# First full version: scan attention, layer norm, routed top-2 expert FFN with split fp16 weights and indirect gather/scatter, final layer norm

A Trainium2 kernel in raw Bass, reviewed for correctness before it was run.

## The reference

~~~python
import numpy as np
import jax
import jax.numpy as jnp
def _softmax(x, axis=-1):
    return jax.nn.softmax(x, axis=axis)
def _gelu(x):
    return jax.nn.gelu(x, approximate=True)
def _silu(x):
    return jax.nn.silu(x)
def _sigmoid(x):
    return jax.nn.sigmoid(x)
def _layernorm(x, axis=-1, eps=1e-05):
    m = jnp.mean(x, axis=axis, keepdims=True)
    v = jnp.var(x, axis=axis, keepdims=True)
    return (x - m) / jnp.sqrt(v + eps)
def _scatter_add(tgt, idx, src, axis=0):
    return tgt.at[idx].add(src)
def _segment_sum(src, seg, n):
    return jax.ops.segment_sum(src, seg, n)
kernel_name = 'mk_seq_postln_d1_jaxref_r4_8f288c'
def setup_inputs(seed: int=0):
    np.random.seed(seed)
    _w = jnp.asarray
    def _L0_attn_setup():
        import jax, jax.numpy as jnp
        import numpy as np
        B, T, D = (8, 1024, 256)
        def _ssm_scan(a_bc, bx):
            def combine(e1, e2):
                a1, u1 = e1
                a2, u2 = e2
                return (a1 * a2, a2 * u1 + u2)
            _, y = jax.lax.associative_scan(combine, (a_bc, bx), axis=1)
            return y
        key = jax.random.key(seed)
        k_x, k_a, k_b, k_w, k_bo = jax.random.split(key, 5)
        x = jax.random.normal(k_x, (B, T, D), dtype=jnp.float32)
        a = jax.random.normal(k_a, (D,), dtype=jnp.float32) * 0.5
        b = jax.random.normal(k_b, (D,), dtype=jnp.float32)
        w_out = jax.random.normal(k_w, (D, D), dtype=jnp.float32) * (1.0 / np.sqrt(D))
        b_out = jax.random.normal(k_bo, (D,), dtype=jnp.float32) * 0.01
        return {'x': x, 'a': a, 'b': b, 'w_out': w_out, 'b_out': b_out}
    _L0_attn_in = _L0_attn_setup()
    def _L0_ffn_setup():
        import jax, jax.numpy as jnp
        import numpy as np
        N_EXPERTS = 8
        TOP_K = 2
        key = jax.random.key(seed)
        k1, k2, k3, k4 = jax.random.split(key, 4)
        B, T, C, H, E = (2, 512, 256, 1024, N_EXPERTS)
        x = jax.random.normal(k1, (B, T, C), dtype=jnp.float32)
        router_w = jax.random.normal(k2, (E, C), dtype=jnp.float32) * 0.02
        w1 = jax.random.normal(k3, (E, C, H), dtype=jnp.float32) * (1.0 / np.sqrt(C))
        w2 = jax.random.normal(k4, (E, H, C), dtype=jnp.float32) * (1.0 / np.sqrt(H))
        return {'x': x, 'router_w': router_w, 'w1': w1, 'w2': w2}
    _L0_ffn_in = _L0_ffn_setup()
    _d = {'L0_attn_x': _L0_attn_in['x'], 'L0_attn_a': _L0_attn_in['a'], 'L0_attn_b': _L0_attn_in['b'], 'L0_attn_w_out': _L0_attn_in['w_out'], 'L0_attn_b_out': _L0_attn_in['b_out'], 'L0_ffn_router_w': _L0_ffn_in['router_w'], 'L0_ffn_w1': _L0_ffn_in['w1'], 'L0_ffn_w2': _L0_ffn_in['w2']}
    _x0 = _d['L0_attn_x']
    _d['L0_attn_x'] = jax.random.normal(jax.random.fold_in(jax.random.key(seed), 1), (8, 512, 256), dtype=_x0.dtype)
    del _x0
    return _d
def reference(L0_attn_x, L0_attn_a, L0_attn_b, L0_attn_w_out, L0_attn_b_out, L0_ffn_router_w, L0_ffn_w1, L0_ffn_w2):
    def _L0_attn_ref(x, a, b, w_out, b_out):
        import jax, jax.numpy as jnp
        import numpy as np
        B, T, D = (8, 1024, 256)
        def _ssm_scan(a_bc, bx):
            def combine(e1, e2):
                a1, u1 = e1
                a2, u2 = e2
                return (a1 * a2, a2 * u1 + u2)
            _, y = jax.lax.associative_scan(combine, (a_bc, bx), axis=1)
            return y
        ah = jnp.tanh(a)
        bx = b * x
        a_bc = jnp.broadcast_to(ah, x.shape)
        y = _ssm_scan(a_bc, bx)
        return jnp.einsum('btd,ed->bte', y, w_out) + b_out
    def _L0_ffn_ref(x, router_w, w1, w2):
        import jax, jax.numpy as jnp
        import numpy as np
        N_EXPERTS = 8
        TOP_K = 2
        B, T, C = x.shape
        E = N_EXPERTS
        xf = x.reshape(-1, C)
        logits = jnp.einsum('nc,ec->ne', xf, router_w)
        probs = jax.nn.softmax(logits, axis=-1)
        top_w, top_i = jax.lax.top_k(probs, TOP_K)
        top_w = top_w / jnp.sum(top_w, axis=-1, keepdims=True)
        comb = jnp.einsum('nk,nke->ne', top_w, jax.nn.one_hot(top_i, E, dtype=xf.dtype))
        h = jax.nn.gelu(jnp.einsum('nc,ech->enh', xf, w1), approximate=False)
        y = jnp.einsum('enh,ehc->enc', h, w2)
        out = jnp.einsum('ne,enc->nc', comb, y)
        return out.reshape(B, T, C)
    x = L0_attn_x
    x = _layernorm(x + _L0_attn_ref(x, L0_attn_a, L0_attn_b, L0_attn_w_out, L0_attn_b_out), axis=-1)
    x = _layernorm(x + _L0_ffn_ref(x, L0_ffn_router_w, L0_ffn_w1, L0_ffn_w2), axis=-1)
    return x
_drawn_inputs = setup_inputs
def setup_inputs(seed=0):
    import zlib
    import numpy as np
    out = dict(_drawn_inputs(seed))
    spreads = {}
    factors = {}
    for name, (base, spread) in spreads.items():
        noise = np.random.default_rng([zlib.crc32(name.encode()), seed]).standard_normal(out[name].shape)
        drawn = base * np.exp(spread * noise) if base else spread * noise
        out[name] = jnp.asarray(drawn.astype(out[name].dtype))
    for name, factor in factors.items():
        out[name] = (out[name] * factor).astype(out[name].dtype)
    return out
~~~

## The kernel

A first version; none has passed the check yet.

The kernel runs the whole layer on five hand-synchronised engines, software-pipelined by `skewed`. It scans and projects 256-token chunks, normalises them at a scale of 2048, and routes each token to two of eight experts. Routed tokens are packed into at most 71 tiles of 128 and gathered by row. They go through each tile's expert with high and low fp16 parts to keep close to fp32 accuracy, and results are scattered back by (choice, token). A last pass combines, normalises and stores. The converted weights overwrite the fp32 weights one slot behind them.

~~~python
from contextlib import ExitStack
import concourse.bass as bass
from concourse import mybir
F32 = mybir.dt.float32
F16 = mybir.dt.float16
BF16 = mybir.dt.bfloat16
I32 = mybir.dt.int32
U32 = mybir.dt.uint32
ALU = mybir.AluOpType
ACT = mybir.ActivationFunctionType
AX = mybir.AxisListType
P = 128
EPS = 1e-5
XS = 2048.0
S_TOP = 16384.0
def later(c):
    return not isinstance(c, int) or c >= 2
def skewed(eng, n, stages):
    deepest = max(lag for lag, _ in stages)
    lo = deepest + 2 + (deepest % 2)
    hi = n - (n - lo) % 2
    def straight(steps):
        for s in steps:
            for lag, stage in stages:
                if 0 <= s - lag < n:
                    stage(s - lag, (s - lag) % 2, (s - lag) // 2)
    straight(range(lo))
    with eng.Fori(lo // 2, hi // 2) as i:
        for v in range(2):
            for lag, stage in stages:
                stage(i * 2 + (v - lag), (v - lag) % 2, i + (v - lag) // 2)
    straight(range(hi, n + deepest))
def build(nc, x, a, b, w_out, b_out, router_w, w1, w2, out, xh_rows, xs_rows, y_rows):
    B, S, D = x.shape
    E, _, H = w1.shape
    N = B * S
    NT = N // P
    DC = D // P
    HC = H // P
    K = 2
    CT = 2
    CH = CT * P
    NCH = N // CH
    NJ = (K * N - E) // P + E
    WE = DC * H
    assert S == 2 * CH and WE == HC * D and DC == 2 and NT * E <= 512
    x_c = x.rearrange("b (h k p) d -> (b h) p k d", h=2, p=P)
    out_c = out.rearrange("b (h k p) d -> (b h) p k d", h=2, p=P)
    xh_c = xh_rows.rearrange("(c k p) n -> c p k n", k=CT, p=P)
    xs_c = xs_rows.rearrange("(c k p) n -> c p k n", k=CT, p=P)
    y_c = y_rows.rearrange("(s c k p) n -> s c p k n", s=K, k=CT, p=P)
    w_c = [w1.rearrange("e (c p) h -> e p c h", p=P), w2.rearrange("e (c p) n -> e p c n", p=P)]
    with ExitStack() as ctx:
        def sb(name, shape, dt):
            return ctx.enter_context(nc.sbuf_tensor(name, shape, dt))
        def sem(name):
            return ctx.enter_context(nc.semaphore(name))
        def pair(name):
            return [sem(f"{name}{u}") for u in range(2)]
        bank = [ctx.enter_context(nc.psum_tensor(f"bank{i}", [P, 512], F32)) for i in range(8)]
        wbuf = [sb(f"wbuf{m}", [P, E + 1, WE], F32) for m in range(2)]
        spare = [w[:, 0, :] for w in wbuf]
        wpart = [w[:, :, :].rearrange("p e n -> p (e n)").bitcast(F16) for w in wbuf]
        def w16(m, e, off, n):
            return wpart[m][:, bass.ds(e * (2 * WE) + off, n)]
        ident = sb("ident", [P, P], F32)
        ident16 = sb("ident16", [P, P], F16)
        before16 = sb("before16", [P, P], F16)
        ones16 = sb("ones16", [P, P], F16)
        rev = sb("rev", [P, NT, E], F32)
        iota_r = sb("iota_r", [P, P], F32)
        keep = sb("keep", [P, E, NT], F32)
        tile_k = sb("tile_k", [P, E, NT], F32)
        code = sb("code", [P, NT], F32)
        iota_j = sb("iota_j", [P, NJ, E], F32)
        zero_e = sb("zero_e", [P, E], F32)
        one_e = sb("one_e", [P, E], F32)
        ab = sb("ab", [P, 2, DC], F32)
        th = sb("th", [P, DC], F32)
        decay = spare[1][:, 0:512].rearrange("p (c n) -> p c n", c=DC)
        bout = spare[1][:, 512:1024].rearrange("p (c n) -> p c n", c=CT)
        woT = spare[1][:, 1024:1536].rearrange("p (c n) -> p c n", c=DC)
        wo = spare[0][:, 0:512].rearrange("p (c n) -> p c n", c=DC)
        rw = spare[0][0:E, 512:512 + D]
        ones_ch = spare[0][:, 768:768 + CH]
        rwT = sb("rwT", [P, DC, E], F32)
        def ring(name, shape, dt):
            return [sb(f"{name}{u}", shape, dt) for u in range(2)]
        xin = ring("xin", [P, CT, D], F32)
        xpb = ring("xpb", [P, CT, D], F32)
        ybx = ring("ybx", [P, 2, DC, CH], F32)
        y = [v[:, 0] for v in ybx]
        bx = [v[:, 1] for v in ybx]
        res = ring("res", [P, CT, D], F32)
        xs = ring("xs", [P, CT, D], F32)
        xhl = ring("xhl", [P, CT, 2 * D], F16)
        xsT = ring("xsT", [P, DC * CH], F32)
        stats = ring("stats", [P, CT, 6], F32)
        mv = ring("mv", [P, CT, 2], F32)
        std = ring("std", [P, CT], F32)
        rstd = ring("rstd", [P, CT], F32)
        shift = ring("shift", [P, CT], F32)
        eps1 = sb("eps1", [P, 1], F32)
        eps2 = sb("eps2", [P, 1], F32)
        junk = spare[0][:, 1024:2048].bitcast(BF16)
        sq = sb("sq", [P, 2, E], F32)
        sqm = sb("sqm", [P, 2], F32)
        sqa = sb("sqa", [P, 2], F32)
        top = sb("top", [P, 2], F32)
        pow2 = sb("pow2", [P, 2], F32)
        ipow2 = sb("ipow2", [P, 2], F32)
        ws = sb("ws", [P, 2], F32)
        hs = sb("hs", [P, 1], F32)
        unz = sb("unz", [P, 1], F32)
        uny = sb("uny", [P, 1], F32)
        def rt(name, shape=(P, NT, E), dt=F32):
            return sb(name, list(shape), dt)
        lg, ex, pr = rt("lg"), rt("ex"), rt("pr")
        eq, oh1, oh2 = rt("eq"), rt("oh1"), rt("oh2")
        mx, sm, rs = rt("mx", (P, NT)), rt("sm", (P, NT)), rt("rs", (P, NT))
        p1, p2, k1 = rt("p1", (P, NT)), rt("p2", (P, NT)), rt("k1", (P, NT))
        wab = rt("wab", (P, K, NT))
        both = rt("both", (P, E, NT), F16)
        ptot, incl, slot = rt("ptot", (P, E, NT)), rt("incl", (P, E, NT)), rt("slot", (P, E, NT))
        cnt, nt, endt, base = rt("cnt", (P, E)), rt("nt", (P, E)), rt("endt", (P, E)), rt("base", (P, E))
        sl = rt("sl", (P, K, NT))
        sli, slr_i, slj_i = (rt(n, (P, K, NT), I32) for n in ("sli", "slr_i", "slj_i"))
        slr, slj = rt("slr", (P, K, NT)), rt("slj", (P, K, NT))
        past = rt("past", (1, NJ, E))
        expf = rt("expf", (1, NJ))
        expert = rt("expert", (1, NJ + 1), I32)
        row1h = [rt(f"row1h{i}", (P, P), F16) for i in range(4)]
        col1h = [rt(f"col1h{i}", (P, NJ), F16) for i in range(4)]
        v0, vs, va, vneg, vk = (rt(n, (P, NJ)) for n in ("v0", "vs", "va", "vneg", "vk"))
        tok = rt("tok", (P, NJ))
        src = rt("src", (P, NJ), U32)
        dst = rt("dst", (P, NJ), U32)
        isrc = ring("isrc", [P, 1], U32)
        idst = ring("idst", [P, 1], U32)
        xg = [v[:, 0] for v in xhl]
        xgT = [v[:, 1] for v in xhl]
        g = [v[:, :, :, :].rearrange("p s c n -> p (s c n)") for v in ybx]
        hh = [v[:, :].bitcast(F16) for v in xsT]
        hl = [v[:, :, :].rearrange("p k d -> p (k d)").bitcast(F16) for v in xpb]
        ys = [v[:, 0] for v in res]
        xf, yf0, yf1, rf, of = bx, xpb, xin, res, xs
        yf = [yf0, yf1]
        small_loaded = sem("small_loaded")
        consts_made = sem("consts_made")
        iota_made = sem("iota_made")
        th_ready = sem("th_ready")
        decay_ready = sem("decay_ready")
        param_T = sem("param_T")
        param_ready = sem("param_ready")
        x_loaded = pair("x_loaded")
        xT_done = sem("xT_done")
        bx_done = sem("bx_done")
        scan_done = sem("scan_done")
        proj_done = sem("proj_done")
        xpb_done = sem("xpb_done")
        add_done = sem("add_done")
        stat_done = sem("stat_done")
        mv_done = sem("mv_done")
        std_done = sem("std_done")
        rstd_done = sem("rstd_done")
        norm_done = sem("norm_done")
        hi_done = sem("hi_done")
        lo_done = sem("lo_done")
        xh_stored = pair("xh_stored")
        xs_stored = pair("xs_stored")
        t2_done = sem("t2_done")
        xsT_done = sem("xsT_done")
        logit_done = sem("logit_done")
        w_loaded = pair("w_loaded")
        sq_done = sem("sq_done")
        sqa_done = sem("sqa_done")
        top_done = sem("top_done")
        scales_ready = sem("scales_ready")
        whi_done = sem("whi_done")
        w_ready = sem("w_ready")
        dve_step = sem("dve_step")
        ex_in = sem("ex_in")
        ex_out = sem("ex_out")
        both_ready = sem("both_ready")
        rank_done = sem("rank_done")
        onehot_ready = sem("onehot_ready")
        onehot_used = sem("onehot_used")
        place_done = sem("place_done")
        route_ready = sem("route_ready")
        isrc_ready = sem("isrc_ready")
        idst_ready = sem("idst_ready")
        xg_loaded = pair("xg_loaded")
        xgT_done = sem("xgT_done")
        xgT_ready = sem("xgT_ready")
        up_done = sem("up_done")
        gelu_done = sem("gelu_done")
        hh_done = sem("hh_done")
        h_ready = sem("h_ready")
        down_done = sem("down_done")
        ys_ready = sem("ys_ready")
        y_stored = pair("y_stored")
        f_loaded = pair("f_loaded")
        f_half = sem("f_half")
        f_sum = sem("f_sum")
        f_stat = sem("f_stat")
        f_mv = sem("f_mv")
        f_std = sem("f_std")
        f_rstd = sem("f_rstd")
        f_out = sem("f_out")
        f_stored = pair("f_stored")
        def apart(eng, semaphore, value):
            eng.wait_ge(semaphore, value)
            eng.sem_inc(passed, 1)
        passed = sem("passed")
        block = ctx.enter_context(nc.Block())
        @block.sync
        def _(sp):
            def load_x(c, u, half):
                if later(c):
                    sp.wait_ge(xT_done, c - 1)
                    sp.wait_ge(xpb_done, c - 1)
                sp.dma_start(xin[u][:, :, :], x_c[bass.ds(c, 1)].rearrange("a p k d -> (a p) k d")
                             ).then_inc(x_loaded[u], 16)
            def store_x(c, u, half):
                sp.wait_ge(norm_done, c + 1)
                sp.dma_start(xs_c[bass.ds(c, 1)].rearrange("a p k n -> (a p) k n"), xs[u][:, :, :]
                             ).then_inc(xs_stored[u], 16)
                sp.wait_ge(hi_done, c + 1)
                sp.wait_ge(lo_done, c + 1)
                sp.dma_start(xh_c[bass.ds(c, 1)].rearrange("a p k n -> (a p) k n"), xhl[u][:, :, :]
                             ).then_inc(xh_stored[u], 16)
            for c in range(2):
                load_x(c, c, 0)
            with nc.allow_non_contiguous_dma(reason="two vectors, one element a partition"):
                sp.dma_start(ab[:, 0, :], a.rearrange("(c p) -> p c", p=P)).then_inc(small_loaded, 16)
                sp.dma_start(ab[:, 1, :], b.rearrange("(c p) -> p c", p=P)).then_inc(small_loaded, 16)
            sp.dma_start(wo[:, :, :], w_out.rearrange("(c p) d -> p c d", p=P)).then_inc(small_loaded, 16)
            sp.dma_start(rw[:, :], router_w).then_inc(small_loaded, 16)
            for k in range(CT):
                sp.dma_start(bout[:, k, :], b_out.partition_broadcast(P)).then_inc(small_loaded, 16)
            skewed(sp, NCH - 2, [(0, lambda c, u, half: load_x(c + 2, u, half + 1)),
                                 (2, store_x)])
            for c in range(NCH - 2, NCH):
                store_x(c, c % 2, c // 2)
            def load_f(c, u, half):
                if later(c):
                    sp.wait_ge(f_sum, CT * (c - 1))
                sp.dma_start(xf[u][:, :, :], xs_c[bass.ds(c, 1)].rearrange("a p k n -> (a p) k n")
                             ).then_inc(f_loaded[u], 16)
                for s in range(K):
                    sp.dma_start(yf[s][u][:, :, :],
                                 y_c[s, bass.ds(c, 1)].rearrange("a p k n -> (a p) k n")
                                 ).then_inc(f_loaded[u], 16)
            def store_f(c, u, half):
                sp.wait_ge(f_out, CT * (c + 1))
                sp.dma_start(out_c[bass.ds(c, 1)].rearrange("a p k d -> (a p) k d"), of[u][:, :, :]
                             ).then_inc(f_stored[u], 16)
            for u in range(2):
                sp.wait_ge(xs_stored[u], 16 * (NCH // 2))
                sp.wait_ge(y_stored[u], 16 * ((NJ + 1 - u) // 2))
            skewed(sp, NCH, [(0, load_f), (2, store_f)])
            for u in range(2):
                sp.wait_ge(f_stored[u], 16 * (NCH // 2))
        @block.gpsimd
        def _(pool):
            made = [0]
            def fill(ins):
                made[0] += 1
                ins.then_inc(iota_made, 1)
                pool.wait_ge(iota_made, made[0])
            nc.gpsimd.memset(ones_ch[:, :], 1.0)
            nc.gpsimd.memset(eps1[:, :], EPS / XS ** 2)
            nc.gpsimd.memset(eps2[:, :], EPS * XS ** 2)
            fill(nc.gpsimd.memset(ident[:, :], 0.0))
            fill(nc.gpsimd.affine_select(out=ident[:, :], in_=ident[:, :], compare_op=ALU.not_equal, fill=1.0,
                                         base=0, pattern=[[-1, P]], channel_multiplier=1))
            nc.gpsimd.tensor_copy(ident16[:, :], ident[:, :]).then_inc(consts_made, 1)
            def residual(c, u, half):
                pool.wait_ge(x_loaded[u], 16 * (half + 1))
                if later(c):
                    pool.wait_ge(add_done, c - 1)
                nc.gpsimd.tensor_tensor(xpb[u][:, :, :], xin[u][:, :, :], bout[:, :, :], ALU.add
                                        ).then_inc(xpb_done, 1)
            def low_part(c, u, half):
                pool.wait_ge(hi_done, c + 1)
                nc.gpsimd.tensor_tensor(xhl[u][:, :, D:2 * D], xs[u][:, :, :], xhl[u][:, :, 0:D], ALU.subtract
                                        ).then_inc(lo_done, 1)
            pool.wait_ge(small_loaded, 16 * 6)
            skewed(pool, NCH, [(0, residual), (3, low_part)])
            fill(nc.gpsimd.memset(ones16[:, :], 1.0))
            nc.gpsimd.affine_select(out=before16[:, :], in_=ones16[:, :], compare_op=ALU.is_gt, fill=0.0,
                                    base=0, pattern=[[1, P]], channel_multiplier=-1)
            nc.gpsimd.iota(rev[:, :, :], pattern=[[0, NT], [-1, E]], base=E, channel_multiplier=0,
                           allow_small_or_imprecise_dtypes=True)
            nc.gpsimd.iota(iota_r[:, :], pattern=[[1, P]], base=0, channel_multiplier=0,
                           allow_small_or_imprecise_dtypes=True)
            nc.gpsimd.iota(tile_k[:, :, :], pattern=[[0, E], [P, NT]], base=0, channel_multiplier=0,
                           allow_small_or_imprecise_dtypes=True)
            nc.gpsimd.iota(iota_j[:, :, :], pattern=[[1, NJ], [0, E]], base=0, channel_multiplier=0,
                           allow_small_or_imprecise_dtypes=True)
            nc.gpsimd.iota(code[:, 0:NT // 2], pattern=[[P, NT // 2]], base=1, channel_multiplier=1,
                           allow_small_or_imprecise_dtypes=True)
            nc.gpsimd.iota(code[:, NT // 2:NT], pattern=[[-P, NT // 2]], base=-1, channel_multiplier=-1,
                           allow_small_or_imprecise_dtypes=True)
            nc.gpsimd.memset(keep[:, :, 1:NT], 1.0)
            nc.gpsimd.memset(keep[:, :, 0:1], 0.0)
            nc.gpsimd.memset(one_e[:, :], 1.0)
            nc.gpsimd.memset(zero_e[:, :], 0.0).then_inc(consts_made, 1)
            pool.wait_ge(sqa_done, 1)
            nc.gpsimd.partition_all_reduce(sqa[:, :], sqm[:, :], P, bass.bass_isa.ReduceOp.max
                                           ).then_inc(sqa_done, 1)
            def gather(j, u, half):
                if later(j):
                    apart(pool, xg_loaded[u], 16 * half)
                nc.gpsimd.tensor_copy(isrc[u][:, :], src[:, bass.ds(j, 1)]).then_inc(isrc_ready, 1)
                pool.wait_ge(isrc_ready, j + 1)
                if later(j):
                    apart(pool, xgT_done, j - 1)
                nc.gpsimd.indirect_dma_start(
                    out=xg[u][:, :], out_offset=None, in_=xh_rows,
                    in_offset=bass.IndirectOffsetOnAxis(ap=isrc[u][:, 0:1], axis=0)).then_inc(xg_loaded[u], 16)
            def scatter(j, u, half):
                if later(j):
                    apart(pool, y_stored[u], 16 * half)
                nc.gpsimd.tensor_copy(idst[u][:, :], dst[:, bass.ds(j, 1)]).then_inc(idst_ready, 1)
                pool.wait_ge(idst_ready, j + 1)
                apart(pool, ys_ready, j + 1)
                nc.gpsimd.indirect_dma_start(
                    out=y_rows, out_offset=bass.IndirectOffsetOnAxis(ap=idst[u][:, 0:1], axis=0),
                    in_=ys[u][:, :], in_offset=None, bounds_check=K * N - 1, oob_is_err=False
                    ).then_inc(y_stored[u], 16)
            for u in range(2):
                pool.wait_ge(xh_stored[u], 16 * (NCH // 2))
            pool.wait_ge(route_ready, 1)
            skewed(pool, NJ, [(0, gather), (3, scatter)])
        @block.tensor
        def _(pe):
            def transpose_x(c, u, half):
                pe.wait_ge(x_loaded[u], 16 * (half + 1))
                if later(c):
                    pe.wait_ge(bx_done, c - 1)
                for dc in range(DC):
                    for k in range(CT):
                        last = pe.transpose(bank[u][:, dc * CH + k * P:dc * CH + (k + 1) * P],
                                            xin[u][:, k, dc * P:(dc + 1) * P], ident[:, :])
                last.then_inc(xT_done, 1)
            def project(c, u, half):
                pe.wait_ge(scan_done, c + 1)
                if later(c):
                    pe.wait_ge(add_done, c - 1)
                for k in range(CT):
                    for dc in range(DC):
                        last = pe.matmul(bank[2 + u][:, k * D:(k + 1) * D], y[u][:, dc, k * P:(k + 1) * P],
                                         woT[:, dc, :], start=(dc == 0), stop=(dc == DC - 1))
                last.then_inc(proj_done, 1)
            def transpose_xs(c, u, half):
                pe.wait_ge(norm_done, c + 1)
                if later(c):
                    pe.wait_ge(xsT_done, c - 1)
                for dc in range(DC):
                    for k in range(CT):
                        last = pe.transpose(bank[4 + u][:, dc * CH + k * P:dc * CH + (k + 1) * P],
                                            xs[u][:, k, dc * P:(dc + 1) * P], ident[:, :])
                last.then_inc(t2_done, 1)
            def logits(c, u, half):
                pe.wait_ge(xsT_done, c + 1)
                for k in range(CT):
                    for dc in range(DC):
                        last = pe.matmul(bank[6][:, bass.ds((c * CT + k) * E, E)],
                                         xsT[u][:, dc * CH + k * P:dc * CH + (k + 1) * P],
                                         rwT[:, dc, :], start=(dc == 0), stop=(dc == DC - 1))
                last.then_inc(logit_done, 1)
            pe.wait_ge(consts_made, 1)
            pe.wait_ge(small_loaded, 16 * 6)
            for dc in range(DC):
                for ec in range(DC):
                    pe.transpose(bank[7][:, dc * D + ec * P:dc * D + (ec + 1) * P],
                                 wo[:, ec, dc * P:(dc + 1) * P], ident[:, :])
                last = pe.transpose(bank[6][:, dc * E:(dc + 1) * E], rw[:, dc * P:(dc + 1) * P],
                                    ident[0:E, 0:E])
            last.then_inc(param_T, 1)
            pe.wait_ge(param_ready, 1)
            skewed(pe, NCH, [(0, transpose_x), (2, project), (4, transpose_xs), (5, logits)])
            pe.wait_ge(both_ready, 1)
            pe.wait_ge(consts_made, 2)
            both_v = both[:, :, :].rearrange("p e t -> p (e t)")
            pe.matmul(bank[5][:, 0:E * NT], before16[:, :], both_v, start=True, stop=True)
            pe.matmul(bank[4][:, 0:E * NT], ones16[:, :], both_v, start=True, stop=True).then_inc(rank_done, 1)
            for t in range(NT):
                for k in range(K):
                    n = t * K + k
                    pe.wait_ge(onehot_ready, n + 1)
                    pe.matmul(bank[k][:, 0:NJ], row1h[n % 4][:, :], col1h[n % 4][:, :],
                              start=(t == 0), stop=(t == NT - 1)).then_inc(onehot_used, 1)
            def transpose_g(j, u, half):
                pe.wait_ge(xg_loaded[u], 16 * (half + 1))
                if later(j):
                    pe.wait_ge(xgT_ready, j - 1)
                t16 = bank[4 + u][:, :].bitcast(F16)
                for q in range(4):
                    last = pe.transpose(t16[:, q * P:(q + 1) * P], xg[u][:, q * P:(q + 1) * P], ident16[:, :])
                last.then_inc(xgT_done, 1)
            def up(j, u, half):
                pe.wait_ge(xgT_ready, j + 1)
                e = pe.value_load(expert[0:1, bass.ds(j, 1)], min_val=0, max_val=E - 1)
                if later(j):
                    pe.wait_ge(gelu_done, 2 * (j - 1))
                hi, lo = xgT[u][:, 0:D], xgT[u][:, D:2 * D]
                for hc in range(HC):
                    o = bank[2 * u + hc // 4][:, (hc % 4) * P:(hc % 4 + 1) * P]
                    for dc in range(DC):
                        c = slice(dc * P, (dc + 1) * P)
                        w_hi = w16(0, e, dc * H + hc * P, P)
                        w_lo = w16(0, e, WE + dc * H + hc * P, P)
                        pe.matmul(o, w_hi, hi[:, c], start=(dc == 0), stop=False)
                        pe.matmul(o, w_hi, lo[:, c], start=False, stop=False)
                        last = pe.matmul(o, w_lo, hi[:, c], start=False, stop=(dc == DC - 1))
                    if hc % 4 == 3:
                        last.then_inc(up_done, 1)
            def down(j, u, half):
                e = pe.value_load(expert[0:1, bass.ds(j, 1)], min_val=0, max_val=E - 1)
                if later(j):
                    pe.wait_ge(ys_ready, j - 1)
                o = bank[6 + u][:, 0:D]
                for hc in range(HC):
                    if hc % 4 == 0:
                        pe.wait_ge(h_ready, 2 * j + hc // 4 + 1)
                    c = slice(hc * P, (hc + 1) * P)
                    w_hi = w16(1, e, hc * D, D)
                    w_lo = w16(1, e, WE + hc * D, D)
                    pe.matmul(o, hh[u][:, c], w_hi, start=(hc == 0), stop=False)
                    pe.matmul(o, hh[u][:, c], w_lo, start=False, stop=False)
                    last = pe.matmul(o, hl[u][:, c], w_hi, start=False, stop=(hc == HC - 1))
                last.then_inc(down_done, 1)
            pe.wait_ge(route_ready, 1)
            pe.wait_ge(w_ready, 2 * E)
            skewed(pe, NJ, [(0, transpose_g), (1, up), (2, down)])
        @block.scalar
        def _(act):
            def load_w(n):
                act.dma_start(wbuf[n % 2][:, bass.ds(n // 2 + 1, 1), :].rearrange("p a n -> p (a n)"),
                              w_c[n % 2][n // 2]).then_inc(w_loaded[n % 2], 16)
            def square_w(c, u, half):
                act.wait_ge(w_loaded[u], 16 * (half + 1))
                act.wait_ge(sq_done, c)
                act.activation(junk[:, :], wbuf[u][:, bass.ds(half + 1, 1), :].rearrange("p a n -> p (a n)"),
                               ACT.Square, accum_out=sq[:, u, bass.ds(half, 1)]).then_inc(sq_done, 1)
            def load_weights(c, u, half):
                dstv = wbuf[u][:, bass.ds(half + 1, 1), :].rearrange("p a (c n) -> p (a c) n", c=w_c[u].shape[2])
                act.dma_start(dstv, w_c[u][bass.ds(half, 1)].rearrange("a p c n -> (a p) c n")
                              ).then_inc(w_loaded[u], 16)
            def scale_b(c, u, half):
                act.wait_ge(xT_done, c + 1)
                if later(c):
                    act.wait_ge(scan_done, c - 1)
                for dc in range(DC):
                    last = act.activation(bx[u][:, dc, :], bank[u][:, dc * CH:(dc + 1) * CH], ACT.Copy,
                                          scale=ab[:, 1, dc:dc + 1])
                last.then_inc(bx_done, 1)
            def deviation(c, u, half):
                act.wait_ge(mv_done, c + 1)
                if later(c):
                    act.wait_ge(rstd_done, c - 1)
                act.activation(std[u][:, :], mv[u][:, :, 1], ACT.Sqrt, bias=eps1[:, 0:1], scale=XS ** -2
                               ).then_inc(std_done, 1)
            def high_part(c, u, half):
                act.wait_ge(norm_done, c + 1)
                if later(c):
                    act.wait_ge(xh_stored[u], 16 * half)
                    act.wait_ge(lo_done, c - 1)
                act.activation(xhl[u][:, :, 0:D], xs[u][:, :, :], ACT.Copy).then_inc(hi_done, 1)
            def copy_xsT(c, u, half):
                act.wait_ge(t2_done, c + 1)
                if later(c):
                    act.wait_ge(logit_done, c - 1)
                act.activation(xsT[u][:, :], bank[4 + u][:, :], ACT.Copy).then_inc(xsT_done, 1)
            act.wait_ge(small_loaded, 16 * 6)
            act.activation(th[:, :], ab[:, 0, :], ACT.Tanh).then_inc(th_ready, 1)
            act.wait_ge(param_T, 1)
            act.activation(rwT[:, :, :].rearrange("p c e -> p (c e)"), bank[6][:, 0:DC * E], ACT.Copy)
            act.activation(woT[:, :, :].rearrange("p c e -> p (c e)"), bank[7][:, :], ACT.Copy
                           ).then_inc(param_ready, 1)
            act.wait_ge(consts_made, 1)
            skewed(act, NCH, [(0, scale_b), (3, deviation), (4, high_part), (4, copy_xsT),
                              (2, square_w), (0, load_weights)])
            act.wait_ge(sqa_done, 2)
            act.activation(top[:, :], sqa[:, :], ACT.Sqrt).then_inc(top_done, 1)
            act.wait_ge(ex_in, 1)
            act.activation(ex[:, :, :], ex[:, :, :], ACT.Exp, scale=1.0 / XS).then_inc(ex_out, 1)
            act.wait_ge(scales_ready, 1)
            for e in range(E):
                for m in range(2):
                    n = 2 * e + m
                    if e:
                        act.wait_ge(w_ready, n - 1)
                    act.activation(w16(m, e, 0, WE), wbuf[m][:, e + 1, :], ACT.Copy, scale=ws[:, m:m + 1]
                                   ).then_inc(whi_done, 1)
            def gelu(j, u, half):
                for q in range(2):
                    act.wait_ge(up_done, 2 * j + q + 1)
                    if later(j):
                        act.wait_ge(h_ready, 2 * (j - 1))
                    act.activation(g[u][:, q * 512:(q + 1) * 512], bank[2 * u + q][:, :], ACT.Gelu,
                                   scale=unz[:, 0:1]).then_inc(gelu_done, 1)
            def copy_y(j, u, half):
                act.wait_ge(down_done, j + 1)
                if later(j):
                    act.wait_ge(y_stored[u], 16 * half)
                act.activation(ys[u][:, :], bank[6 + u][:, 0:D], ACT.Copy).then_inc(ys_ready, 1)
            skewed(act, NJ, [(0, gelu), (1, copy_y)])
            def f_deviation(c, u, half):
                act.wait_ge(f_mv, c + 1)
                if later(c):
                    act.wait_ge(f_rstd, 2 * (c - 1))
                act.activation(std[u][:, :], mv[u][:, :, 1], ACT.Sqrt, bias=eps2[:, 0:1]).then_inc(f_std, 1)
            def f_apply(c, u, half):
                act.wait_ge(f_rstd, 2 * (c + 1))
                if later(c):
                    act.wait_ge(f_stored[u], 16 * half)
                for k in range(CT):
                    act.activation(of[u][:, k, :], rf[u][:, k, :], ACT.Identity, bias=shift[u][:, k:k + 1],
                                   scale=rstd[u][:, k:k + 1]).then_inc(f_out, 1)
            skewed(act, NCH, [(0, f_deviation), (1, f_apply)])
        @block.vector
        def _(dve):
            def scan(c, u, half):
                dve.wait_ge(bx_done, c + 1)
                if later(c):
                    dve.wait_ge(proj_done, c - 1)
                if u == 1:
                    dve.wait_ge(scan_done, c)
                for dc in range(DC):
                    last = dve.tensor_tensor_scan(
                        out=y[u][:, dc, :], data0=decay[:, dc, :], data1=bx[u][:, dc, :],
                        initial=0.0 if u == 0 else y[0][:, dc, CH - 1:CH], op0=ALU.mult, op1=ALU.add)
                last.then_inc(scan_done, 1)
            def add(c, u, half):
                dve.wait_ge(proj_done, c + 1)
                dve.wait_ge(xpb_done, c + 1)
                dve.tensor_tensor(res[u][:, :, :].rearrange("p k d -> p (k d)"), bank[2 + u][:, :],
                                  xpb[u][:, :, :].rearrange("p k d -> p (k d)"), ALU.add).then_inc(add_done, 1)
            def statistics(c, u, half):
                dve.wait_ge(add_done, c + 1)
                for k in range(CT):
                    last = dve.bn_stats(stats[u][:, k, :], res[u][:, k, :])
                last.then_inc(stat_done, 1)
                apart(dve, stat_done, c + 1)
                for k in range(CT):
                    last = dve.bn_aggr(mv[u][:, k, :], stats[u][:, k, :])
                last.then_inc(mv_done, 1)
            def normalise(c, u, half):
                dve.wait_ge(std_done, c + 1)
                dve.reciprocal(rstd[u][:, :], std[u][:, :]).then_inc(rstd_done, 1)
                if later(c):
                    dve.wait_ge(xs_stored[u], 16 * half)
                    dve.wait_ge(t2_done, c - 1)
                    dve.wait_ge(hi_done, c - 1)
                    dve.wait_ge(lo_done, c - 1)
                dve.wait_ge(rstd_done, c + 1)
                for k in range(CT):
                    last = dve.tensor_scalar(xs[u][:, k, :], res[u][:, k, :], mv[u][:, k, 0:1],
                                             rstd[u][:, k:k + 1], ALU.subtract, ALU.mult)
                last.then_inc(norm_done, 1)
            dve.wait_ge(th_ready, 1)
            dve.wait_ge(consts_made, 1)
            for dc in range(DC):
                last = dve.tensor_scalar(decay[:, dc, :], ones_ch[:, :], th[:, dc:dc + 1], None, ALU.mult)
            last.then_inc(decay_ready, 1)
            dve.wait_ge(decay_ready, 1)
            skewed(dve, NCH, [(1, scan), (2, add), (3, normalise), (2, statistics)])
            step = [0]
            def link(ins):
                step[0] += 1
                ins.then_inc(dve_step, 1)
                dve.wait_ge(dve_step, step[0])
            def over_e(v):
                return v[:, :].unsqueeze(2).to_broadcast([P, NT, E])
            def over_t(v):
                return v[:, :].unsqueeze(2).to_broadcast([P, E, NT])
            def te(v):
                return v[:, :, :].rearrange("p e t -> p t e")
            dve.wait_ge(sq_done, 2 * E)
            dve.tensor_reduce(sqm[:, :], sq[:, :, :], AX.X, ALU.max).then_inc(sqa_done, 1)
            dve.wait_ge(logit_done, NCH)
            dve.wait_ge(consts_made, 2)
            link(dve.tensor_copy(lg[:, :, :].rearrange("p t e -> p (t e)"), bank[6][:, 0:NT * E]))
            link(dve.tensor_reduce(mx[:, :], lg[:, :, :], AX.X, ALU.max))
            dve.tensor_tensor(ex[:, :, :], lg[:, :, :], over_e(mx), ALU.subtract).then_inc(ex_in, 1)
            dve.wait_ge(top_done, 1)
            link(dve.tensor_scalar(top[:, :], top[:, :], 2.0 ** -40, None, ALU.max))
            link(dve.tensor_scalar(pow2[:, :].bitcast(I32), top[:, :].bitcast(I32), 0x7F800000, None,
                                   ALU.bitwise_and))
            link(dve.reciprocal(ipow2[:, :], pow2[:, :]))
            link(dve.tensor_scalar(ws[:, :], ipow2[:, :], S_TOP, None, ALU.mult))
            dve.tensor_scalar(unz[:, :], pow2[:, 0:1], 1.0 / (S_TOP * XS), None, ALU.mult)
            link(dve.tensor_scalar(hs[:, :], ipow2[:, 0:1], S_TOP / 256, None, ALU.mult))
            dve.scalar_tensor_tensor(out=uny[:, :], in0=pow2[:, 0:1], scalar=256 * XS / S_TOP ** 2,
                                     in1=pow2[:, 1:2], op0=ALU.mult, op1=ALU.mult).then_inc(scales_ready, 1)
            dve.wait_ge(ex_out, 1)
            link(dve.tensor_reduce(sm[:, :], ex[:, :, :], AX.X, ALU.add))
            link(dve.reciprocal(rs[:, :], sm[:, :]))
            link(dve.tensor_tensor(pr[:, :, :], ex[:, :, :], over_e(rs), ALU.mult))
            link(dve.tensor_reduce(p1[:, :], pr[:, :, :], AX.X, ALU.max))
            link(dve.tensor_tensor(eq[:, :, :], pr[:, :, :], over_e(p1), ALU.is_equal))
            link(dve.tensor_tensor(eq[:, :, :], eq[:, :, :], rev[:, :, :], ALU.mult))
            link(dve.tensor_reduce(k1[:, :], eq[:, :, :], AX.X, ALU.max))
            link(dve.tensor_tensor(oh1[:, :, :], rev[:, :, :], over_e(k1), ALU.is_equal))
            link(dve.scalar_tensor_tensor(out=pr[:, :, :], in0=oh1[:, :, :], scalar=-4.0, in1=pr[:, :, :],
                                          op0=ALU.mult, op1=ALU.add))
            link(dve.tensor_reduce(p2[:, :], pr[:, :, :], AX.X, ALU.max))
            link(dve.tensor_tensor(eq[:, :, :], pr[:, :, :], over_e(p2), ALU.is_equal))
            link(dve.tensor_tensor(eq[:, :, :], eq[:, :, :], rev[:, :, :], ALU.mult))
            link(dve.tensor_reduce(k1[:, :], eq[:, :, :], AX.X, ALU.max))
            link(dve.tensor_tensor(oh2[:, :, :], rev[:, :, :], over_e(k1), ALU.is_equal))
            dve.tensor_tensor(te(both), oh1[:, :, :], oh2[:, :, :], ALU.add).then_inc(both_ready, 1)
            link(dve.tensor_tensor(sm[:, :], p1[:, :], p2[:, :], ALU.add))
            link(dve.reciprocal(rs[:, :], sm[:, :]))
            link(dve.tensor_scalar(rs[:, :], rs[:, :], uny[:, 0:1], None, ALU.mult))
            dve.tensor_tensor(wab[:, 0, :], p1[:, :], rs[:, :], ALU.mult)
            dve.tensor_tensor(wab[:, 1, :], p2[:, :], rs[:, :], ALU.mult)
            dve.wait_ge(rank_done, 1)
            link(dve.tensor_copy(ptot[:, :, :].rearrange("p e t -> p (e t)"), bank[4][:, 0:E * NT]))
            link(dve.tensor_tensor_scan(out=incl[:, :, :].rearrange("p e t -> p (e t)"),
                                        data0=keep[:, :, :].rearrange("p e t -> p (e t)"),
                                        data1=ptot[:, :, :].rearrange("p e t -> p (e t)"),
                                        initial=0.0, op0=ALU.mult, op1=ALU.add))
            link(dve.tensor_copy(cnt[:, :], incl[:, :, NT - 1]))
            link(dve.tensor_tensor(slot[:, :, :], tile_k[:, :, :], over_t(cnt), ALU.is_lt))
            link(dve.tensor_reduce(nt[:, :], slot[:, :, :], AX.X, ALU.add))
            link(dve.tensor_tensor_scan(out=endt[:, :], data0=one_e[:, :], data1=nt[:, :], initial=0.0,
                                        op0=ALU.mult, op1=ALU.add))
            link(dve.tensor_tensor(base[:, :], endt[:, :], nt[:, :], ALU.subtract))
            link(dve.tensor_scalar(base[:, :], base[:, :], float(P), None, ALU.mult))
            link(dve.tensor_tensor(incl[:, :, :], incl[:, :, :], ptot[:, :, :], ALU.subtract))
            link(dve.tensor_tensor(incl[:, :, :], incl[:, :, :], over_t(base), ALU.add))
            link(dve.tensor_tensor(slot[:, :, :].rearrange("p e t -> p (e t)"), bank[5][:, 0:E * NT],
                                   incl[:, :, :].rearrange("p e t -> p (e t)"), ALU.add))
            dve.tensor_tensor(eq[:, :, :], oh1[:, :, :], te(slot), ALU.mult)
            link(dve.tensor_tensor(ex[:, :, :], oh2[:, :, :], te(slot), ALU.mult))
            dve.tensor_reduce(sl[:, 0, :], eq[:, :, :], AX.X, ALU.add)
            link(dve.tensor_reduce(sl[:, 1, :], ex[:, :, :], AX.X, ALU.add))
            link(dve.tensor_copy(sli[:, :, :], sl[:, :, :]))
            dve.tensor_scalar(slr_i[:, :, :], sli[:, :, :], P - 1, None, ALU.bitwise_and)
            link(dve.tensor_scalar(slj_i[:, :, :], sli[:, :, :], 7, None, ALU.logical_shift_right))
            dve.tensor_copy(slr[:, :, :], slr_i[:, :, :])
            link(dve.tensor_copy(slj[:, :, :], slj_i[:, :, :]))
            for t in range(NT):
                for k in range(K):
                    n = t * K + k
                    if n >= 4:
                        dve.wait_ge(onehot_used, n - 3)
                    dve.tensor_scalar(row1h[n % 4][:, :], iota_r[:, :], slr[:, k, t:t + 1], None, ALU.is_equal)
                    dve.tensor_scalar(col1h[n % 4][:, :], iota_r[:, 0:NJ], slj[:, k, t:t + 1],
                                      code[:, t:t + 1], ALU.is_equal, ALU.mult).then_inc(onehot_ready, 1)
            link(dve.tensor_tensor(past[:, :, :], iota_j[0:1, :, :],
                                   endt[0:1, :].unsqueeze(1).to_broadcast([1, NJ, E]), ALU.is_ge))
            link(dve.tensor_reduce(expf[:, :], past[:, :, :], AX.X, ALU.add))
            dve.tensor_scalar(expert[:, 0:NJ], expf[:, :], float(E - 1), None, ALU.min)
            dve.wait_ge(onehot_used, NT * K)
            link(dve.tensor_copy(v0[:, :], bank[0][:, 0:NJ]))
            dve.tensor_tensor(vs[:, :], bank[1][:, 0:NJ], v0[:, :], ALU.add)
            link(dve.tensor_scalar(vk[:, :], bank[1][:, 0:NJ], 0.0, float(N), ALU.not_equal, ALU.mult))
            link(dve.tensor_scalar(vneg[:, :], vs[:, :], 0.0, float(N // 2), ALU.is_lt, ALU.mult))
            dve.tensor_scalar(v0[:, :], vs[:, :], 0.0, 4.0 * N, ALU.is_equal, ALU.mult)
            link(dve.scalar_tensor_tensor(out=va[:, :], in0=vs[:, :], scalar=-1.0, in1=vs[:, :],
                                          op0=ALU.mult, op1=ALU.max))
            link(dve.tensor_tensor(va[:, :], va[:, :], vneg[:, :], ALU.add))
            link(dve.tensor_scalar(tok[:, :], va[:, :], -1.0, 0.0, ALU.add, ALU.max))
            dve.tensor_copy(src[:, :], tok[:, :])
            link(dve.tensor_tensor(tok[:, :], tok[:, :], vk[:, :], ALU.add))
            link(dve.tensor_tensor(tok[:, :], tok[:, :], v0[:, :], ALU.add))
            dve.tensor_copy(dst[:, :], tok[:, :]).then_inc(route_ready, 1)
            for e in range(E):
                for m in range(2):
                    dve.wait_ge(whi_done, 2 * e + m + 1)
                    dve.scalar_tensor_tensor(out=w16(m, e, WE, WE), in0=wbuf[m][:, e + 1, :],
                                             scalar=ws[:, m:m + 1], in1=w16(m, e, 0, WE),
                                             op0=ALU.mult, op1=ALU.subtract).then_inc(w_ready, 1)
            def columns(j, u, half):
                dve.wait_ge(xgT_done, j + 1)
                if later(j):
                    dve.wait_ge(up_done, 2 * (j - 1))
                dve.tensor_copy(xgT[u][:, :], bank[4 + u][:, :].bitcast(F16)[:, 0:2 * D]).then_inc(xgT_ready, 1)
            def split(j, u, half):
                if later(j):
                    dve.wait_ge(down_done, j - 1)
                for q in range(2):
                    c = slice(q * 512, (q + 1) * 512)
                    dve.wait_ge(gelu_done, 2 * j + q + 1)
                    dve.tensor_scalar(hh[u][:, c], g[u][:, c], hs[:, 0:1], None, ALU.mult).then_inc(hh_done, 1)
                    dve.wait_ge(hh_done, 2 * j + q + 1)
                    dve.scalar_tensor_tensor(out=hl[u][:, c], in0=g[u][:, c], scalar=hs[:, 0:1],
                                             in1=hh[u][:, c], op0=ALU.mult, op1=ALU.subtract
                                             ).then_inc(h_ready, 1)
            skewed(dve, NJ, [(0, columns), (1, split)])
            def f_first(c, u, half):
                dve.wait_ge(f_loaded[u], 48 * (half + 1))
                if later(c):
                    dve.wait_ge(f_out, CT * (c - 1))
                for s in range(K):
                    for k in range(CT):
                        last = dve.scalar_tensor_tensor(
                            out=rf[u][:, k, :], in0=yf[s][u][:, k, :], scalar=wab[:, s, bass.ds(c * CT + k, 1)],
                            in1=xf[u][:, k, :] if s == 0 else rf[u][:, k, :], op0=ALU.mult, op1=ALU.add)
                        last.then_inc(f_sum if s else f_half, 1)
                    if s == 0:
                        dve.wait_ge(f_half, CT * (c + 1))
                dve.wait_ge(f_sum, CT * (c + 1))
                for k in range(CT):
                    last = dve.bn_stats(stats[u][:, k, :], rf[u][:, k, :])
                last.then_inc(f_stat, 1)
                apart(dve, f_stat, c + 1)
                for k in range(CT):
                    last = dve.bn_aggr(mv[u][:, k, :], stats[u][:, k, :])
                last.then_inc(f_mv, 1)
            def f_second(c, u, half):
                dve.wait_ge(f_std, c + 1)
                if later(c):
                    dve.wait_ge(f_out, CT * (c - 1))
                dve.reciprocal(rstd[u][:, :], std[u][:, :]).then_inc(f_rstd, 1)
                dve.wait_ge(f_rstd, 2 * c + 1)
                dve.scalar_tensor_tensor(out=shift[u][:, :], in0=mv[u][:, :, 0], scalar=-1.0, in1=rstd[u][:, :],
                                         op0=ALU.mult, op1=ALU.mult).then_inc(f_rstd, 1)
            skewed(dve, NCH, [(0, f_first), (1, f_second)])
_INS = ["L0_attn_x", "L0_attn_a", "L0_attn_b", "L0_attn_w_out", "L0_attn_b_out", "L0_ffn_router_w", "L0_ffn_w1",
        "L0_ffn_w2"]
def kernel(**inputs):
    import numpy as np
    import concourse.bacc as bacc
    from concourse.bass_utils import run_bass_kernel_spmd
    nc = bacc.Bacc("TRN2", target_bir_lowering=False, num_devices=1)
    arrays, args = {}, []
    for name in _INS:
        v = np.ascontiguousarray(inputs[name])
        arrays[name] = v
        args.append(nc.dram_tensor(name, v.shape, mybir.dt.from_np(v.dtype), kind="ExternalInput").ap())
    B, S, D = inputs["L0_attn_x"].shape
    args.append(nc.dram_tensor("out", (B, S, D), F32, kind="ExternalOutput").ap())
    args.append(nc.dram_tensor("xh_rows", (B * S, 2 * D), F16, kind="Internal").ap())
    args.append(nc.dram_tensor("xs_rows", (B * S, D), F32, kind="Internal").ap())
    args.append(nc.dram_tensor("y_rows", (2 * B * S, D), F32, kind="Internal").ap())
    build(nc, *args)
    r = run_bass_kernel_spmd(nc, [arrays], core_ids=[0])
    return r.results[0]["out"]
~~~

## The check

The check is the build for the chip, then a run in the instruction-level simulator with its race detector on. The run must end, and the outputs must be finite and agree with the reference within bounds. The ways it can end:

A. it passes
B. a data race: two accesses to the same memory (SBUF, PSUM or DRAM) that nothing orders, a PSUM bank conflict among them
C. a semaphore race: a wait that different increments can meet, or an increment or clear that is not ordered with a wait and can change what the wait sees
D. deadlock or hang: instructions wait on each other for ever, whether the build finds the cycle, the simulator stops, or the run times out
E. NaN or inf turns up in an output or on the way
F. wrong values: finite, but they differ from the reference by more than the check allows
G. a read of memory that was never written or still holds another tile's data, or an access out of bounds
H. the build refuses the kernel: no space, an operand or instruction that the hardware rules do not allow, or a check of the builder such as low-precision accumulation
I. the chip stops the program with an error

## The review, before the run

Sizes: N=4096, NT=32, NCH=16, NJ=(8192-8)//128+8=71, WE=2048.

**Space.** The two `wbuf` take 147456 bytes per partition. The rings take 32 KiB, and constants plus routing tiles about 26 KiB. The total is near 207000, against roughly 208 KiB usable (Trainium skill, SBUF page). It fits with a few KiB left. PSUM is exactly eight banks.

**`skewed`.** With deepest lag 5, `lo`=8; with lags 0 and 3 over 71 trips, `lo`=6 and `hi`=70. Inside each loop every c is at least 2 and below n, so `later` agrees with the integer case. `i + (v - lag) // 2` equals c//2.

**Phase 1 reuse.**
- `xin` reloads after `xT_done` and `xpb_done` c-1.
- `bx` is rewritten after `scan_done` c-1, and `y` after `proj_done` c-1.
- `xs` waits for `xs_stored`, `t2_done`, `hi_done` and `lo_done`.
- `mv` is rewritten only after `normalise(c-2)` has waited for `std_done`.
- Odd chunks wait `scan_done` c before reading `y[0]`'s last column.
- SP issues `load_x(s+2)` before the store that depends on later ACT steps, so no wait cycle closes.

**Weight conversion.** High part n overwrites the slot whose fp32 data low part n-2 read, and `act.wait_ge(w_ready, n - 1)` is exactly that count. Slot 0 holds `wo`, `rw`, `decay`, `bout`, `woT`, `ones_ch` and `junk`; all their readers precede `scales_ready`. Only one load per `w_loaded[u]` is in flight, because `square_w(s-2)` precedes `load_weights(s)`.

**Routing.** `before16` gives an exclusive rank and `keep` restarts the tile scan per expert. The sum of ceil(cnt/128) is at most 71. `code` spans ±2048, exact in fp16. Negative codes get N/2 back, giving the right token. Empty slots gather row 0 and carry dst 16384, above `bounds_check` 8191. All 8192 rows of `y_rows` are written, so the final loads read no unwritten DRAM. One-hot buffers wait `onehot_used` n-3, correct for four buffers.

**PSUM.** The two placement groups interleave but sit in banks 0 and 1. The groups packed into the `up` banks and bank 6 run one after another, so a start clears only bits of finished groups (PSUM page). ACT and DVE reads are on banks PE has released: `gelu_done` 2(j-1), `xgT_ready` j-1, `ys_ready` j-1.

**Phase 2.** `isrc` and `idst` are rewritten after the DMA of j-2 completes. `xgT` waits `up_done` 2(j-1), and `hh`/`hl` wait `down_done` j-1. `copy_y` waits for scatter j-2. Walking Pool, PE, ACT and DVE step by step, with ACT's steps counted one later than the others', each wait points to an earlier step or an earlier stage of the same step. The final counts are 36 and 35 scatters, matching `(NJ + 1 - u) // 2`.

**Final pass.** Three loads per chunk give 48. `f_half`, `f_sum` and `f_out` advance by 2 per chunk, as does `f_rstd`. The aliases `xf`, `yf` and `rf` are free because SP waits on every scatter first.

**Semaphores.** Waits on shared semaphores ask for the full total (`small_loaded` 96). `sqa_done` is raised by DVE, then by Pool only after waiting for 1. Nothing waits on `passed`.

**Numerics.** `xs` is at most 2048·16=32768, within fp16. `ws` is a power of two, and w·ws stays below 32768. `unz`, `hs` and `uny` cancel to XS·y, and `eps2` matches that scale.

**Doubtful places.** Least trusted is `scatter`: j waits only for `y_stored[u]` of j-2, so j-1 may still be writing `y_rows`. The rows differ, since slots are unique and empties are dropped. Only a detector that takes an indirect write as the whole tensor would object. `dve.tensor_copy(src[:, :], tok[:, :])` followed by an in-place update of `tok` relies on DVE order for a write after a read. Many register-offset operands in `up` and `down` lean on register allocation. `ACT.Gelu` must be the erf form or near it.

Chances: A 62%, B 14%, C 3%, D 4%, E 1%, F 5%, G 2%, H 8%, I 1%.

Forecast: A

## The result

The version passed the check.

## Why

The evidence is one passing check; no earlier try and no run with a line left out is shown. Every slip below is worked out from the code and marked not run.

**Pipelining.** `skewed` keeps three things true inside `Fori`. Every c is at least 2, the parity `(v - lag) % 2` is that of c, and the loop meets its straight ends. The first and the third rest on `lo = deepest + 2 + (deepest % 2)` being even and at least two past the deepest lag; the parity holds for any `lo`. For PE in phase 1, deepest is 5, so `lo` is 8 and the loop covers steps 8 to 15. Without the last term `lo` would be 7 and `lo // 2` 3. Step 6 would then be emitted twice and step 14 skipped, which puts PE's semaphore counts out of step with the other engines (not run).

**Weights converted in place.** Expert e's fp32 data sit in slot e+1 and its fp16 halves go into slot e. High part n overwrites what low part n-2 reads on DVE. `act.wait_ge(w_ready, n - 1)` is met once low parts 0 to n-2 are done. With `n - 2`, ACT could write under that read (not run). Slot 0 also holds `wo`, `rw`, `woT`, `decay`, `bout`, `ones_ch` and `junk`. The wait on `scales_ready` follows the last use of each.

**Handover to phase 2.** `xg`, `g`, `hh`, `hl` and `ys` reuse phase 1 rings. The gather waits for both `xh_stored` totals. The other writers come after `route_ready`, directly or through PE, and DVE raises it only after `logit_done` reached NCH and its own phase 1 work ended.

**Routing.** The tile count is at most (8192 + 8·127)//128 = 71, which equals NJ. `code` stays within ±2048, exact in fp16. An empty slot gathers row 0 and gets `dst` 4N = 16384, above the bound 8191. With a factor N in place of `4.0 * N` it would hit row 4096, the second choice of token 0 (not run). All 8192 real rows are written, so the last pass reads no unwritten DRAM.

**Scatter.** Scatters j-1 and j may overlap in `y_rows`, since the latest scatter that j waits for is j-2, through `y_stored[u]`. Their kept rows differ. The check raised no race; whether its detector compares rows or skips indirect writes is not shown.

**PSUM.** The placement groups stay open together but use `bank[0]` and `bank[1]`. Groups packed in one bank, as in `up` and `logits`, run one after another. A later start clears only the bits of finished groups and not their data, as the PSUM page of the Trainium skill states. Opening both placement groups in one bank would have lost partial sums (not run). DVE's two-input reads take one PSUM operand each, which is why `v0` is copied to SBUF first.

**Semaphores.** Loads and stores in a ring have one semaphore per slot, and the next DMA on a slot is issued only after the previous one was waited for. `f_loaded` counts three loads and is waited for at 48 per trip.

**Numerics.** `ws` is a power of two with |w·ws| below 32768, and a normalised row of 256 keeps `xs` within 32768. `unz`, `hs` and `uny` cancel to XS times y, and `eps2` carries XS squared.

The evidence does not settle how near the error came to its bound, or whether another seed would pass.

## On a chip

The pass does not show how accurate the `Sqrt` and `Gelu` tables are on other inputs; the ScalarE page of the Trainium skill gives `Sqrt` a loose 65536 ULP generation budget, though it measured 58 ULP on [1,2). Nothing shown settles whether the dropped rows of `bounds_check` and the overlapping scatters behave the same on hardware.

## The review in hindsight

The forecast was right. Among its grounds were counts worked out from the code: `act.wait_ge(w_ready, n - 1)` matched against the slot that high part n overwrites, NJ = 71 against the largest tile sum, and 36 and 35 scatters against `(NJ + 1 - u) // 2`.

The doubt about overlapping scatters was placed well. The argument that the kept rows are unique was the right one, and the detector's granularity stayed open.

There is a real gap. The aliases of the final pass were checked, but those entering phase 2 (`xg` on `xhl`, `g` on `ybx`, `hh` on `xsT`, `hl` on `xpb`, `ys` on `res`) were never traced. The `xh_stored` totals and the `route_ready` wait would have closed them in a line. The absence of a wait cycle in phase 2 was also stated without the steps written out.

## What to carry to other kernels

When a kernel reuses buffers under new names between phases, list each alias with its last old access and first new writer, and find the wait that joins them. In a software-pipelined loop unrolled by two over two slots, as here, check that the first looped step is even and at least two past the deepest lag; the join with the straight steps and the "two trips ago" waits depend on it. Give each in-flight DMA slot its own semaphore, as the DMA page of the Trainium skill advises, and wait for the running total of all increments it has taken up to and including that trip.
